# A change to a kernel

A Trainium2 kernel in raw Bass. Each change is traced through the code before it is run; then its result is given, and at the end why.

## The inputs

From the reference program:

~~~python
kernel_name = 'mk_gnn_preln_d4_gnn_r32_1f10a5'
~~~

The reference program's inputs, by name, type and shape:

~~~text
x: float32 [3125, 32]
src: int32 [53125]
dst: int32 [53125]
edge_attr_16: float32 [53125, 16]
edge_type_20: int32 [53125]
L0_gnn_V1: float32 [8, 32, 32]
L0_gnn_a1: float32 [20, 8]
L0_gnn_loop1: float32 [32, 32]
L0_gnn_b1: float32 [32]
L0_gnn_V2: float32 [8, 32, 32]
L0_gnn_a2: float32 [20, 8]
L0_gnn_loop2: float32 [32, 32]
L0_gnn_b2: float32 [32]
L2_gnn_W1f: float32 [80, 64]
L2_gnn_b1f: float32 [64]
L2_gnn_W2f: float32 [64, 32]
L2_gnn_b2f: float32 [32]
L2_gnn_W1b: float32 [80, 64]
L2_gnn_b1b: float32 [64]
L2_gnn_W2b: float32 [64, 32]
L2_gnn_b2b: float32 [32]
L2_gnn_W1n: float32 [64, 64]
L2_gnn_b1n: float32 [64]
L2_gnn_W2n: float32 [64, 32]
L2_gnn_b2n: float32 [32]
L3_gnn_Wq: float32 [32, 32]
L3_gnn_Wk: float32 [32, 32]
L3_gnn_Wv: float32 [32, 32]
L3_gnn_Wo: float32 [32, 32]
~~~

## The kernel

This version passes the check below. Parts that the changes do not touch are left out, as marked.

~~~python
from contextlib import ExitStack
import concourse.bass as bass
from concourse import mybir
ALU = mybir.AluOpType
ACT = mybir.ActivationFunctionType
F32 = mybir.dt.float32
BF16 = mybir.dt.bfloat16
F16 = mybir.dt.float16
I32 = mybir.dt.int32
U32 = mybir.dt.uint32
AX_X = mybir.AxisListType.X
P = 128
N = 3125
E = 53125
R = 20
NBASIS = 8
F = 32
FE = 16
HID = 64
HEADS, DH = 4, 8
LN_EPS = 1e-5
NB = (N + P - 1) // P
NP_ = NB * P
# ... lines 24 to 34 stand in the diff
assert EC % (SG * SB) == 0
QJ = (NB // 4) * P + LAST
NEG = -1.0e30
OW = F + HEADS
BANK = 512
class Steps:
    def __init__(self, eng, sem, base=0):
        self.eng, self.sem, self.base, self.count = eng, sem, base, 0
    def done(self, instruction):
# ... lines 44 to 61 stand in the diff
        return stack.enter_context(nc.sbuf_tensor(name, shape, dt))
    def ps(stack, name, shape, dt=F32):
        return stack.enter_context(nc.psum_tensor(name, shape, dt))
    taken = []
    def sem(stack, name):
        taken.append(stack.enter_context(nc.semaphore(name)))
        return taken[-1]
# ... lines 69 to 79 left out
    with ctx:
# ... lines 81 to 86 left out
        s = {
            "ident": sb(ctx, "ident", [P, P]),
            "identb": sb(ctx, "identb", [P, P], BF16),
            "iota": sb(ctx, "iota", [P, P]),
            "ones": sb(ctx, "ones", [P, P]),
            "x": sb(ctx, "x_nodes", [P, NB * F]),
            "h": sb(ctx, "h_nodes", [P, NB * F]),
            "xc": sb(ctx, "x_centred", [P, NB * F]),
            "sq": sb(ctx, "x_squared", [P, NB * F]),
            "stat": sb(ctx, "ln_stats", [P, 4, NB]),
# ... lines 97 to 102 stand in the diff
        sort_edges(nc, a, s, d, sb, ps, sem)
        relational_layers(nc, a, s, d, sb, ps, sem)
        clear_semaphores()
# ... lines 106 to 113 left out
def sort_edges(nc, a, s, d, sb, ps, sem):
    with ExitStack() as st:
        stage = sb(st, "stage", [EP, EC, REC])
# ... lines 117 to 121 left out
        with ExitStack() as st2:
# ... lines 123 to 130 left out
            tot = sb(st2, "total_counts", [EP, NB])
            toti = sb(st2, "total_counts_int", [EP, NB], I32)
            tiles = sb(st2, "block_tiles", [EP, NB])
            upto = sb(st2, "tiles_up_to_block", [EP, NB])
# ... lines 135 to 151 left out
            with nc.Block() as block:
# ... lines 153 to 165 left out
                def _(pool):
                    pool.memset(s["ident"][:], 0.0).then_inc(consts, 1)
                    pool.memset(s["identb"][:], 0.0).then_inc(consts, 1)
                    pool.memset(s["ones"][:], 1.0).then_inc(consts, 1)
# ... lines 170 to 189 left out
                def _(dve):
# ... lines 191 to 216 left out
                    dve.tensor_tensor(off[:], off[:], run[:, 0:NB], ALU.subtract).then_inc(cols, 1)
# ... lines 218 to 228 left out
                    v.done(dve.scalar_tensor_tensor(out=row[:], in0=tmp2[:], scalar=float(T), in1=tmp[:],
                                                    op0=ALU.mult, op1=ALU.add))
                    dve.wait_ge(cols, 2)
                    v.done(dve.tensor_copy(uptoc[:], pcol[0:NB, 0:1]))
                    dve.wait_ge(consts, 9)
# ... lines 234 to 239 stand in the diff
                def _(pe):
                    pe.wait_ge(consts, 9)
                    pe.wait_ge(counts_ready, 1)
                    pe.matmul(pcnt[:, 0:NB], s["ones"][0:EP, :], cnt[:], start=True, stop=True)
                    pe.matmul(pcnt[:, NB:2 * NB], below[0:EP, :], cnt[:], start=False, stop=True,
                              skip_group_check=True).then_inc(counts_ready, 1)
# ... lines 246 to 251 left out
        with ExitStack() as st2:
# ... lines 253 to 259 left out
            with nc.Block() as block:
                @block.gpsimd
                def _(pool):
                    front["pool"](pool)
                    with pool.Fori(0, EC // (SG * SB)) as it:
                        for g in range(SB):
                            pool.wait_ge(rows_ready, it * SB + g + 1)
                            pool.sem_inc(go, 1)
                            pool.wait_ge(index_ready, it * SB + g + 1)
                            pool.sem_inc(go, 1)
# ... lines 270 to 276 left out
                def _(act):
                    def copies(i, first):
                        for g in range(SB):
                            if not first:
                                act.wait_ge(sent[g], i * (16 * SG))
                            act.copy(sbuf[g][:], stage[:, bass.ds((i * SB + g) * SG, SG), :]).then_inc(rows_ready, 1)
# ... lines 283 to 287 left out
                def _(dve):
                    def copies(i, first):
                        for g in range(SB):
                            if not first:
                                dve.wait_ge(sent[g], i * (16 * SG))
                            dve.tensor_copy(ibuf[g][:], row[:, bass.ds((i * SB + g) * SG, SG)]).then_inc(index_ready, 1)
# ... lines 294 to 303 left out
    with ExitStack() as st:
        f = sb(st, "index_scratch", [P, T])
        back = sem(st, "records_back")
        vs = sem(st, "index_steps")
# ... lines 308 to 319 left out
def norm_vector(dve, s, v, ln_var, ln_std):
# ... lines 321 to 328 left out
    dve.tensor_scalar(stat[:, 1, :], stat[:, 0, :], 1.0 / F, LN_EPS, ALU.mult, ALU.add).then_inc(ln_var, 1)
    dve.wait_ge(ln_std, 1)
    v.done(dve.reciprocal(stat[:, 3, :], stat[:, 2, :]))
    v.done(dve.scalar_tensor_tensor(out=h3, in0=c3, scalar=0.0, in1=bc(3), op0=ALU.max, op1=ALU.mult))
# ... lines 333 to 335 left out
def transpose_nodes(pe, s, pt, h_ready, turned, taken):
    pe.wait_ge(h_ready, 1)
    for c in range((NB + 3) // 4):
        if c >= 2:
            pe.wait_ge(taken, c - 1)
# ... lines 341 to 349 left out
TURNS = (NB + 3) // 4
def table_stage(nc, a, s, d, sb, ps, sem, st, layer):
    half = R * F // 2
# ... lines 353 to 358 left out
    py = [[ps(st, f"p_message{layer}{i}{j}", [P, BANK]) for j in range(2)] for i in range(2)]
    x_in, x_zeroed, w_in, wstep, w_ready = (sem(st, f"{n}{layer}") for n in ("x_in", "x_zeroed", "w_in", "wsteps", "w_ready"))
    h_ready, vs, ln_var, ln_std = (sem(st, f"{n}{layer}") for n in ("h_ready", "vsteps", "ln_var", "ln_std"))
    turned, taken, made = (sem(st, f"{n}{layer}") for n in ("turned", "taken", "messages_made"))
# ... lines 363 to 426 left out
def add_up_pass(nc, s, sb, ps, sem, name, table, index, init, finish):
    with ExitStack() as st:
        rows = [sb(st, f"{name}_rows{b}", [P, G, F]) for b in range(BUFS)]
        ibuf = [sb(st, f"{name}_index{b}", [P, G], U32) for b in range(BUFS)]
        hot = [sb(st, f"{name}_onehot{b}", [P, G, P]) for b in range(BUFS)]
        acc = ps(st, f"{name}_acc", [P, 2 * BANK])
        gathered = [sem(st, f"{name}_gathered{b}") for b in range(BUFS)]
        indexed, hot_ready, used, go = (sem(st, f"{name}_{n}") for n in ("indexed", "onehot_ready", "used", "waits"))
        parts = init(st, acc)
        with nc.Block() as block:
# ... lines 437 to 459 left out
            def _(pe):
                pe.sem_inc(used, BUFS)
                parts["pe"](pe)
                regs = [pe.alloc_register(f"{name}_col{t}") for t in range(G)]
# ... lines 464 to 479 left out
def clear_acc(pe, s, zeros, banks):
    for bank in banks:
        pe.matmul(bank, s["ones"][0:1, :], zeros[0:1, :], start=True, stop=True, skip_group_check=True)
def relational_layers(nc, a, s, d, sb, ps, sem):
# ... lines 484 to 515 left out
    layer(2, lambda st, acc: residual_norm(nc, s, d, sb, ps, sem, "a", acc))
def residual_norm(nc, s, d, sb, ps, sem, tag, acc):
    with ExitStack() as st:
        vs, ln_var, ln_std, h_ready, h_out = (sem(st, f"{n}_{tag}") for n in
                                              ("res_steps", "ln_var", "ln_std", "h_ready", "h_out"))
        with nc.Block() as block:
            @block.vector
            def _(dve):
# ... lines 524 to 526 left out
                dve.sem_inc(h_ready, 1)
# ... lines 528 to 536 left out
def sum_layer(nc, a, s, d, sb, ps, sem):
    with ExitStack() as st0:
        zeros = sb(st0, "sum_zeros", [1, BANK])
# ... lines 540 to 547 left out
        with nc.Block() as block:
            @block.vector
            def _(dve):
                dve.memset(zeros[:], 0.0).then_inc(zeroed, 1)
        add_up_pass(nc, s, sb, ps, sem, "sum", d["nodes"], s["idx_src"], init,
                    lambda st, acc: residual_norm(nc, s, d, sb, ps, sem, "b", acc))
def to_row(ap, n):
# ... lines 555 to 560 stand in the diff
        b2 = sb(st, "flow_b2", [P, 2 * F])
        Wn1 = sb(st, "node_w1", [2 * F, HID])
        bn1 = sb(st, "node_b1", [HID, 1])
# ... lines 564 to 566 left out
        zeros = sb(st, "flow_zeros", [1, BANK])
# ... lines 568 to 570 left out
        with ExitStack() as st2:
# ... lines 572 to 578 left out
            hot = [sb(st2, f"flow_onehot{b}", [P, G, P]) for b in range(BUFS)]
            X = [sb(st2, f"flow_x{b}", [P, G, XW]) for b in range(BUFS)]
            OT = sb(st2, "flow_onehot_turned", [P, G, P])
# ... lines 582 to 584 left out
            rest = [sb(st2, f"flow_rest{b}", [P, G, F]) for b in range(BUFS)]
            parts = [sb(st2, f"flow_parts{b}", [P, G, 3, F], BF16) for b in range(BUFS)]
            S = [sb(st2, f"flow_by_q{b}", [P, G, 3, 4 * F], BF16) for b in range(BUFS)]
            J = [sb(st2, f"flow_onehot_j{b}", [P, G, QJ], BF16) for b in range(BUFS)]
            pOT = ps(st2, "p_onehot_turned", [P, BANK])
            pXT = ps(st2, "p_x_turned", [P, BANK])
            pH = ps(st2, "p_hidden", [P, BANK])
            pQ = ps(st2, "p_dst_rows", [P, BANK])
# ... lines 593 to 599 left out
            with nc.Block() as block:
                @block.sync
                def _(sp):
# ... lines 603 to 610 left out
                    sp.dma_start(b2[:, 0:F], to_row(a["L2_gnn_b2f"], F).to_broadcast([P, F])).then_inc(w_in, 16)
                    sp.dma_start(b2[:, F:2 * F], to_row(a["L2_gnn_b2b"], F).to_broadcast([P, F])).then_inc(w_in, 16)
# ... lines 613 to 625 left out
                def _(dve):
# ... lines 627 to 639 left out
                    for q in range(4):
                        dve.scalar_tensor_tensor(out=qm[:, :, q], in0=sf[:], scalar=float(q), in1=s["rec"][:, :, ONE],
                                                 op0=ALU.is_equal, op1=ALU.mult)
# ... lines 643 to 649 stand in the diff
                            for t in range(G):
                                pool.indirect_dma_start(
                                    out=X[b][:, t, 0:F], out_offset=None, in_=d["nodes"],
                                    in_offset=bass.IndirectOffsetOnAxis(ap=ibuf[b][:, t:t + 1], axis=0))\
                                    .then_inc(gathered[b], 16)
                @block.vector
                def _(dve):
                    MS = 4
                    def indices_and_onehots(i, g, b):
                        dve.wait_ge(used, g + 1)
                        dve.tensor_copy(ibuf[b][:], s["idx_src"][:, bass.ds(g * G, G)]).then_inc(indexed, 1)
# ... lines 661 to 669 left out
                    def messages(i, g, b):
                        v = Steps(dve, ms, g * MS)
                        dve.wait_ge(m_done, g + 1)
                        dve.tensor_tensor(M[b][:], pH[:, 0:2 * G * F].rearrange("p (t f) -> p t f", f=2 * F),
                                          b2[:].unsqueeze(1).to_broadcast([P, G, 2 * F]), ALU.add).then_inc(m_taken, 1)
# ... lines 675 to 681 left out
                        dve.tensor_tensor(parts[b][:, :, 2, :], rest[b][:], parts[b][:, :, 1, :], ALU.subtract)\
                            .then_inc(msg_ready, 1)
                        dve.wait_ge(msg_ready, g + 1)
                        for k in range(3):
                            last = dve.tensor_tensor(
                                S[b][:, :, k, :].rearrange("p t (q f) -> p t q f", q=4),
                                parts[b][:, :, k, :].unsqueeze(2).to_broadcast([P, G, 4, F]),
                                qm[:, bass.ds(g * G, G), :].unsqueeze(3).to_broadcast([P, G, 4, F]), ALU.mult)
                        last.then_inc(s_ready, 1)
                    def step(i, k):
# ... lines 692 to 698 stand in the diff
                        act.wait_ge(xt_done, g + 1)
                        act.copy(X[b][:, :, 2 * F:XW], s["rec"][:, bass.ds(g * G, G), 0:FE + 1]).then_inc(ea_copied, 1)
                    def turned(i, g, b):
                        act.wait_ge(ot_done, g + 1)
                        act.copy(OT[:].rearrange("p t e -> p (t e)"), pOT[:]).then_inc(ot_copied, 1)
# ... lines 704 to 707 left out
                        act.copy(XT[:], pXT[0:XW, :]).then_inc(xt_copied, 1)
                        act.wait_ge(h_done, g + 1)
                        act.activation(H[:], pH[:], ACT.Relu).then_inc(hid_ready, 1)
# ... lines 711 to 717 stand in the diff
                    def col(b, t):
                        return pe.snap(regs[b][t], min_val=0, max_val=(NB - 1) * F)
# ... lines 720 to 748 left out
                    def add_up(i, g, b, t):
                        if t == 0:
                            pe.wait_ge(msg_ready, g + 1)
# ... lines 752 to 762 left out
                    pe.sem_inc(used, BUFS)
                    pe.sem_inc(xt_done, BUFS)
                    pe.sem_inc(m_taken, 1)
                    clear_acc(pe, s, zeros, [x[:, i * BANK:(i + 1) * BANK] for x in (accF, accB) for i in range(2)])
                    def step(i, k):
                        stage(turn_onehots, i, k, 0)
                        stage(add_up, i, k, 2, 0)
                        stage(pick_destinations, i, k, 0)
                        stage(add_up, i, k, 2, 1)
                        stage(turn_inputs, i, k, 0)
                        stage(add_up, i, k, 2, 2)
# ... lines 774 to 780 stand in the diff
            px = [ps(st2, f"p_node{i}", [P, BANK]) for i in range(2)]
            po = ps(st2, "p_node_out", [P, 2 * BANK])
            vs, b_ready, b_turned, b_taken, t_turned, t_taken, h_done, h_ready, o_done, ln_var, ln_std, x_ready, h_out = (
                sem(st2, f"node_{n}") for n in ("steps", "back_ready", "back_turned", "back_taken", "turned", "taken",
                                                "hidden_done", "hidden_ready", "out_done", "ln_var", "ln_std",
                                                "x_ready", "h_out"))
            with nc.Block() as block:
                @block.vector
                def _(dve):
# ... lines 790 to 804 left out
                    dve.wait_ge(o_done, 1)
# ... lines 806 to 817 left out
                def _(pool):
                    pool.memset(HT[HID:HID + 1, :], 1.0).then_inc(x_ready, 1)
                @block.tensor
                def _(pe):
                    pe.wait_ge(b_ready, 1)
                    for c in range(TURNS):
# ... lines 824 to 826 left out
                        pe.transpose(px[c % 2][0:n, 0:P], back[:, c * P:c * P + n], s["ident"][:]).then_inc(b_turned, 1)
                    pe.wait_ge(b_taken, TURNS)
# ... lines 829 to 845 left out
                    pe.wait_ge(h_ready, TURNS)
                    pe.wait_ge(x_ready, 1)
                    for b in range(NB):
                        last = pe.matmul(po[:, b * F:(b + 1) * F], HT[:, b * P:(b + 1) * P], Wn2[:],
                                         start=True, stop=True)
# ... lines 851 to 857 stand in the diff
        w_in = sem(st, "att_weights_in")
# ... lines 859 to 864 stand in the diff
                sem(st2, f"att_{n}") for n in
                ("turned", "taken", "qkv_done", "q_taken", "kv_out", "kv_taken", "h_ready", "w_sent"))
            with nc.Block() as block:
                @block.sync
                def _(sp):
# ... lines 870 to 872 left out
                    sp.wait_ge(kv_taken, TURNS)
# ... lines 874 to 877 left out
                def _(dve):
                    dve.sem_inc(h_ready, 1)
                    copy_transposed(dve, dve.tensor_copy, s, pt, turned, taken)
                    for c in range(TURNS):
                        n = min(4, NB - 4 * c)
                        dve.wait_ge(q_done, c + 1)
# ... lines 884 to 892 stand in the diff
                    pe.wait_ge(taken, TURNS)
                    pe.wait_ge(w_in, 64)
                    for c in range(TURNS):
                        if c >= 2:
                            pe.wait_ge(q_taken, c - 1)
                            pe.wait_ge(kv_taken, c - 1)
                        for b in range(4 * c, min(4 * c + 4, NB)):
                            last = pe.matmul(pp[c % 2][:, 3 * F * (b % 4):3 * F * (b % 4 + 1)],
# ... lines 901 to 910 stand in the diff
            rest = sb(st2, "att_scores_rest", [P, G, HEADS])
# ... lines 912 to 932 stand in the diff
                def _(pool):
                    pool.memset(pick[:], 0.0).then_inc(pre, 1)
                    pool.wait_ge(pre, 1)
                    n = 1
                    for k in range(3):
                        for t in range(G):
                            v = pick[:, t * HEADS:(t + 1) * HEADS, :]
                            pool.affine_select(out=v, in_=v, compare_op=ALU.not_equal, fill=1.0,
                                               base=-((t * 3 + k) * HEADS), pattern=[[-1, HEADS], [0, P]],
                                               channel_multiplier=1).then_inc(pre, 1)
# ... lines 943 to 948 stand in the diff
                    with pool.Fori(0, ROUNDS) as i:
                        for b in range(BUFS):
                            pool.wait_ge(indexed, i * BUFS + b + 1)
                            pool.sem_inc(go, 1)
# ... lines 953 to 958 left out
                def _(dve):
                    VS = 5
                    def indices_and_onehots(i, g, b):
                        dve.wait_ge(o_done, g + 1)
                        dve.tensor_copy(ibuf[b][:], s["idx_src"][:, bass.ds(g * G, G)]).then_inc(indexed, 1)
# ... lines 964 to 967 left out
                    def scores(i, g, b):
# ... lines 969 to 979 left out
                        dve.tensor_tensor(part[b][:, :, 2, :], rest[:], part[b][:, :, 1, :], ALU.subtract)\
                            .then_inc(parts_ready, 1)
                    def maxima(i, g, b):
# ... lines 983 to 1007 stand in the diff
                        act.wait_ge(ot_done, g + 1)
                        flat = lambda x: x[:].rearrange("p t e -> p (t e)")
                        act.copy(flat(OT[b]), pOT[:]).then_inc(ot_copied, 1)
                        act.activation(flat(away[b]), pOT[:], ACT.Identity, scale=-NEG, bias=negb[:, 0:1])\
                            .then_inc(ot_copied, 1)
                    def parts(i, g, b):
                        act.wait_ge(parts_turned, g + 1)
                        act.copy(partT[b][:], pP[0:3 * G * HEADS, 0:P]).then_inc(parts_copied, 1)
                    def exponentials(i, g, b):
# ... lines 1017 to 1023 stand in the diff
                        act.copy(O[:, bass.ds(g * G, G), :].rearrange("p t w -> p (t w)"), pO[:, 0:G * OW])\
                            .then_inc(o_copied, 1)
                    act.sem_inc(max_kept, BUFS)
                    def step(i, k):
                        stage(parts, i, k, 1)
                        stage(exponentials, i, k, 3)
# ... lines 1030 to 1051 stand in the diff
                        pe.sem_inc(go_pe, 1)
                        pe.transpose(pP[0:3 * G * HEADS, 0:P], part[b][:].rearrange("p t k h -> p (t k h)"),
                                     s["identb"][:]).then_inc(parts_turned, 1)
                    def masked_scores(i, g, b, t):
# ... lines 1056 to 1062 stand in the diff
                            last = pe.matmul(r[:, h, :], pick[:, t * HEADS + h, :], partT[b][:],
# ... lines 1064 to 1095 stand in the diff
            dblk = sb(st2, "tile_blocks", [1, T + 1])
            edge = sb(st2, "block_edges", [1, 2 * T])
            m1 = sb(st2, "max_so_far", [P, HEADS, T])
            m2 = sb(st2, "max_of_block", [P, HEADS, T])
            w = sb(st2, "tile_weight", [P, T, HEADS])
# ... lines 1101 to 1121 stand in the diff
                    v.done(dve.tensor_tensor(edge[:, 1:T], dblk[:, 1:T], dblk[:, 0:T - 1], ALU.not_equal))
                    v.done(dve.tensor_scalar(edge[:, 1:T], edge[:, 1:T], NEG, None, ALU.mult))
                    dve.tensor_copy(edge[:, T:2 * T - 1], edge[:, 1:T]).then_inc(e_ready, 1)
# ... lines 1125 to 1130 stand in the diff
                    v.done(last)
                    for h in range(HEADS):
                        last = dve.tensor_tensor_scan(m2[:, h, ::-1], end[:, ::-1], m1[:, h, ::-1], 2 * NEG,
                                                      ALU.add, ALU.max)
                    v.done(last)
                    dve.tensor_tensor(w[:], tmax[:], m2[:].rearrange("p h t -> p t h"), ALU.subtract).then_inc(gap, 1)
# ... lines 1137 to 1147 stand in the diff
                                      a3[:, :, 0:F].rearrange("p b (h e) -> p b h e", e=DH),
                                      den[:].unsqueeze(3).to_broadcast([P, NB, HEADS, DH]), ALU.mult)\
                        .then_inc(att_ready, 1)
                    for c in range(TURNS):
                        n = min(4, NB - 4 * c) * P
                        dve.wait_ge(turned, c + 1)
                        dve.tensor_copy(aT[:, 4 * P * c:4 * P * c + n], pe_[c % 2][0:F, 0:n]).then_inc(taken, 1)
                    dve.wait_ge(o_done, 1)
                    dve.tensor_tensor(s["x"][:], po[:, 0:NB * F], s["x"][:], ALU.add).then_inc(x_ready, 1)
                @block.scalar
                def _(act):
                    act.wait_ge(gap, 1)
                    act.activation(w[:], w[:], ACT.Exp).then_inc(wexp, 1)
# ... lines 1161 to 1182 stand in the diff
                            pe.wait_ge(taken, c - 1)
                        for b in range(4 * c, min(4 * c + 4, NB)):
                            last = pe.transpose(pe_[c % 2][0:F, (b % 4) * P:(b % 4 + 1) * P], att[:, b, :],
                                                s["ident"][:])
                        last.then_inc(turned, 1)
                    pe.wait_ge(taken, TURNS)
# ... lines 1189 to 1191 left out
                    last.then_inc(o_done, 1)
                @block.sync
                def _(sp):
                    sp.wait_ge(x_ready, 1)
                    sp.dma_start(out[0:(NB - 1) * P, :].rearrange("(b p) f -> p b f", p=P),
                                 s["x"][:, 0:(NB - 1) * F].rearrange("p (b f) -> p b f", f=F)).then_inc(x_out, 16)
                    sp.dma_start(out[(NB - 1) * P:N, :], s["x"][0:LAST, (NB - 1) * F:NB * F]).then_inc(x_out, 16)
                    sp.wait_ge(x_out, 32)
# ... lines 1200 to 1217 left out
~~~

## The check

Each version is built for the chip and then run in the instruction-level simulator with its race detector on. The run must end, and the outputs must be finite and agree with the reference within bounds. A version can fail by a data race, a semaphore race, a deadlock, NaN or inf, wrong values, a read of memory that it has not written, or a refusal by the build. The simulator fills memory that was never written with NaN and refuses most reads of bytes that still belong to an earlier tile.

## Change 1, to the kernel above

~~~diff
--- before.py
+++ after.py
@@ -24,11 +24,10 @@
 LAST = N - (NB - 1) * P
 EP, EC = 125, 425
 assert EP * EC == E
-G = 4
+G = 8
 BUFS = 4
 T = ((E - NB) // P + NB + BUFS * G - 1) // (BUFS * G) * (BUFS * G)
-NG = T // G
-ROUNDS = NG // BUFS
+ROUNDS = T // G // BUFS
 ONE, DSTL, SRC, TYPE, REC = FE, FE + 1, FE + 2, FE + 3, FE + 4
 SG = 5
 SB = 5
@@ -44,18 +43,25 @@
         instruction.then_inc(self.sem, 1)
         self.count += 1
         self.eng.wait_ge(self.sem, self.base + self.count)
-def pipeline(eng, step, lag):
+def pipeline(eng, rounds, step, lag):
     for k in range(BUFS):
         step(0, k)
-    with eng.Fori(1, ROUNDS) as i:
+    with eng.Fori(1, rounds) as i:
         for k in range(BUFS):
             step(i, k)
     for k in range(lag):
-        step(ROUNDS, k)
-def stage(function, i, k, behind, *more):
-    i, k = i + (k - behind) // BUFS, (k - behind) % BUFS
-    if not isinstance(i, int) or 0 <= i < ROUNDS:
-        function(i, i * BUFS + k, k, *more)
+        step(rounds, k)
+def stages(rounds):
+    def stage(function, i, k, behind, *more):
+        i, k = i + (k - behind) // BUFS, (k - behind) % BUFS
+        if not isinstance(i, int) or 0 <= i < rounds:
+            function(i, i * BUFS + k, k, *more)
+    return stage
+def split_parts(dve, v, parts, rest, x):
+    v.done(dve.tensor_copy(parts[0], x))
+    v.done(dve.tensor_tensor(rest, x, parts[0], ALU.subtract))
+    v.done(dve.tensor_copy(parts[1], rest))
+    return dve.tensor_tensor(parts[2], rest, parts[1], ALU.subtract)
 def build(nc, a, out):
     ctx = ExitStack()
     def sb(stack, name, shape, dt=F32):
@@ -97,6 +103,8 @@
             "hT": sb(ctx, "h_transposed", [F + 1, NP_]),
             "rec": sb(ctx, "records", [P, T, REC]),
             "dcol": sb(ctx, "dst_columns", [1, 2, T], I32),
+            "last_tile": sb(ctx, "last_tiles", [1, NB], I32),
+            "any_tile": sb(ctx, "any_tiles", [1, NB]),
             "idx_src": sb(ctx, "src_indices", [P, T], U32),
             "idx_msg": sb(ctx, "message_indices", [P, T], U32),
         }
@@ -234,6 +242,9 @@
                     dve.tensor_scalar(past[:], tno[:], uptoc[:, 0:1], None, ALU.is_ge).then_inc(tmap, 1)
                     dve.wait_ge(tmap, 2)
                     v.done(dve.tensor_scalar(dblk[:], pdb[0:1, 0:T], float(NB - 1), None, ALU.min))
+                    dve.tensor_scalar(s["any_tile"][:], tiles[0:1, :], 1.0, None, ALU.min)
+                    v.done(dve.tensor_scalar(tot[0:1, :], upto[0:1, :], -1.0, 0.0, ALU.add, ALU.max))
+                    dve.tensor_scalar(s["last_tile"][:], tot[0:1, :], float(OW), None, ALU.mult)
                     dve.tensor_scalar(s["dcol"][:, 0, :], dblk[:], float(F), None, ALU.mult)
                     dve.tensor_scalar(s["dcol"][:, 1, :], dblk[:], 1.0, None, ALU.mult)
                 @block.tensor
@@ -555,6 +566,9 @@
     return ap.rearrange("(z f) -> z f", z=1)
 def flow_layer(nc, a, s, d, sb, ps, sem):
     XW = 2 * F + FE + 1
+    G = 4
+    rounds = T // G // BUFS
+    stage = stages(rounds)
     with ExitStack() as st:
         W1 = sb(st, "flow_w1", [XW, 2 * HID])
         W2 = sb(st, "flow_w2", [2 * HID, 2 * F])
@@ -643,7 +657,7 @@
             with nc.Block() as block:
                 @block.gpsimd
                 def _(pool):
-                    with pool.Fori(0, ROUNDS) as i:
+                    with pool.Fori(0, rounds) as i:
                         for b in range(BUFS):
                             pool.wait_ge(indexed, i * BUFS + b + 1)
                             pool.sem_inc(go, 1)
@@ -692,7 +706,7 @@
                         stage(messages, i, k, 2)
                         stage(indices_and_onehots, i, k, 0)
                         stage(source_onehots, i, k, 2)
-                    pipeline(dve, step, 2)
+                    pipeline(dve, rounds, step, 2)
                 @block.scalar
                 def _(act):
                     def edges(i, g, b):
@@ -711,7 +725,7 @@
                     def step(i, k):
                         stage(edges, i, k, 0)
                         stage(turned, i, k, 0)
-                    pipeline(act, step, 0)
+                    pipeline(act, rounds, step, 0)
                 @block.tensor
                 def _(pe):
                     regs = [[pe.alloc_register(f"flow_col{b}{t}") for t in range(G)] for b in range(BUFS)]
@@ -774,7 +788,7 @@
                         stage(first_products, i, k, 0)
                         stage(add_up, i, k, 2, 3)
                         stage(second_products, i, k, 0)
-                    pipeline(pe, step, 2)
+                    pipeline(pe, rounds, step, 2)
         with ExitStack() as st2:
             FT = [sb(st2, f"flow_total_turned{i}", [2 * F, 4 * P]) for i in range(2)]
             HT = sb(st2, "node_hidden", [HID + 1, TURNS * 4 * P])
@@ -851,7 +865,7 @@
                     last.then_inc(o_done, 1)
 def attention_layer(nc, a, s, d, out, sb, ps, sem):
     with ExitStack() as st:
-        q = sb(st, "att_q", [P, NB * F])
+        q = sb(st, "att_q_parts", [P, 3, NB * F], BF16)
         Wo = sb(st, "att_wo", [F, F])
         tmax = sb(st, "tile_max", [P, T, HEADS])
         O = sb(st, "tile_sums", [P, T, OW])
@@ -859,6 +873,9 @@
         with ExitStack() as st2:
             Wp = sb(st2, "att_wqkv", [F, 3 * F])
             kv = sb(st2, "att_kv", [P, NB * 2 * F])
+            q32 = sb(st2, "att_q", [P, NB * F])
+            qrest = sb(st2, "att_q_rest", [P, NB * F])
+            qs = sem(st2, "att_q_steps")
             pt = [ps(st2, f"p_att_turn{i}", [P, BANK]) for i in range(2)]
             pp = [ps(st2, f"p_att_qkv{i}", [P, BANK]) for i in range(2)]
             turned, taken, q_done, q_taken, kv_out, kv_taken, h_ready, w_sent = (
@@ -884,9 +901,12 @@
                         dve.tensor_copy(kv[:, 8 * F * c:8 * F * c + 2 * F * n].rearrange("p (b f) -> p b f", b=n),
                                         pp[c % 2][:, 0:3 * F * n].rearrange("p (b f) -> p b f", b=n)[:, :, F:3 * F])\
                             .then_inc(kv_taken, 1)
-                        dve.tensor_scalar(q[:, 4 * F * c:4 * F * c + F * n].rearrange("p (b f) -> p b f", b=n),
+                        dve.tensor_scalar(q32[:, 4 * F * c:4 * F * c + F * n].rearrange("p (b f) -> p b f", b=n),
                                           pp[c % 2][:, 0:3 * F * n].rearrange("p (b f) -> p b f", b=n)[:, :, 0:F],
                                           float(DH) ** -0.5, None, ALU.mult).then_inc(q_taken, 1)
+                    dve.wait_ge(q_taken, TURNS)
+                    v = Steps(dve, qs)
+                    v.done(split_parts(dve, v, [q[:, k, :] for k in range(3)], qrest[:], q32[:]))
                 @block.tensor
                 def _(pe):
                     transpose_nodes(pe, s, pt, h_ready, turned, taken)
@@ -901,10 +921,11 @@
                                              s["hT"][0:F, b * P:(b + 1) * P], Wp[:], start=True, stop=True)
                         last.then_inc(q_done, 1)
         with ExitStack() as st2:
+            PR = 4
             ibuf = [sb(st2, f"att_index{b}", [P, G], U32) for b in range(BUFS)]
-            hot = [sb(st2, f"att_onehot{b}", [P, G, P]) for b in range(BUFS)]
+            hot = [sb(st2, f"att_onehot{b}", [P, G, P], BF16) for b in range(BUFS)]
             KV = [sb(st2, f"att_kv_rows{b}", [P, G, 2 * F]) for b in range(BUFS)]
-            OT = [sb(st2, f"att_onehot_turned{b}", [P, G, P]) for b in range(BUFS)]
+            OT = [sb(st2, f"att_onehot_turned{b}", [P, G, P], BF16) for b in range(BUFS)]
             away = [sb(st2, f"att_mask{b}", [P, G, P], BF16) for b in range(BUFS)]
             prod = sb(st2, "att_products", [P, G, F])
             sc = [sb(st2, f"att_scores{b}", [P, G, HEADS]) for b in range(BUFS)]
@@ -912,21 +933,27 @@
             part = [sb(st2, f"att_score_parts{b}", [P, G, 3, HEADS], BF16) for b in range(BUFS)]
             partT = [sb(st2, f"att_parts_turned{b}", [3 * G * HEADS, P], BF16) for b in range(BUFS)]
             pick = sb(st2, "att_pick", [3 * G * HEADS, G * HEADS, P], BF16)
+            trest = sb(st2, "att_max_rest", [P, G, HEADS])
+            tpart = [sb(st2, f"att_max_parts{b}", [P, 3, G, HEADS], BF16) for b in range(BUFS)]
+            mrest = sb(st2, "att_messages_rest", [P, G, OW])
+            mpart = [sb(st2, f"att_message_parts{b}", [P, 3, G, OW], BF16) for b in range(BUFS)]
             gap = sb(st2, "att_gap", [P, G, HEADS])
             msg = [sb(st2, f"att_messages{b}", [P, G, OW]) for b in range(BUFS)]
             tm = [sb(st2, f"att_tile_max{b}", [P, G, HEADS]) for b in range(BUFS)]
             negb = sb(st2, "att_mask_bias", [P, 1])
-            pOT = ps(st2, "p_att_onehot", [P, BANK])
+            pOT = ps(st2, "p_att_onehot", [P, 2 * BANK], BF16)
             pQ = ps(st2, "p_att_rows", [P, BANK])
             pP = ps(st2, "p_att_parts", [P, 2 * BANK], BF16)
-            pR = [ps(st2, f"p_att_scores{t}", [P, BANK]) for t in range(G)]
+            pR = [ps(st2, f"p_att_scores{t}", [P, BANK]) for t in range(PR)]
             pO = ps(st2, "p_att_sums", [P, BANK])
             (indexed, hot_ready, go, ot_done, ot_copied, q_done, vs, parts_ready, parts_turned, parts_copied,
-             score_done, max_ready, rows_done, gap_ready, e_ready, msg_ready, o_done, o_copied, pre, max_kept, go_pe) = (
+             score_done, max_ready, rows_done, gap_ready, e_ready, msg_ready, o_done, o_copied, pre, max_kept, go_pe,
+             tparts_ready, mparts_ready, ts, mst) = (
                 sem(st2, f"attp_{n}") for n in
                 ("indexed", "hot_ready", "waits", "ot_done", "ot_copied", "q_done", "steps", "parts_ready",
                  "parts_turned", "parts_copied", "score_done", "max_ready", "rows_done", "gap_ready", "e_ready",
-                 "msg_ready", "o_done", "o_copied", "prepared", "max_kept", "tensor_waits"))
+                 "msg_ready", "o_done", "o_copied", "prepared", "max_kept", "tensor_waits",
+                 "max_parts", "message_parts", "max_steps", "message_steps"))
             gathered = [sem(st2, f"att_gathered{b}") for b in range(BUFS)]
             with nc.Block() as block:
                 @block.gpsimd
@@ -943,6 +970,7 @@
                             n += 1
                             pool.wait_ge(pre, n)
                     pool.memset(negb[:], NEG)
+            stage = stages(ROUNDS)
             with nc.Block() as block:
                 @block.gpsimd
                 def _(pool):
@@ -983,25 +1011,34 @@
                         dve.wait_ge(max_kept, g + 1)
                         for t in range(G):
                             dve.wait_ge(score_done, g * G + t + 1)
-                            dve.tensor_reduce(tm[b][:, t, :], pR[t][:].rearrange("p (h e) -> p h e", h=HEADS),
+                            dve.tensor_reduce(tm[b][:, t, :], pR[t % PR][:].rearrange("p (h e) -> p h e", h=HEADS),
                                               AX_X, ALU.max).then_inc(max_ready, 1)
+                    def maxima_parts(i, g, b):
+                        dve.wait_ge(max_ready, g * G + G + PR)
+                        v = Steps(dve, ts, g * 3)
+                        split_parts(dve, v, [tpart[b][:, k] for k in range(3)], trest[:], tm[b][:])\
+                            .then_inc(tparts_ready, 1)
                     def gaps(i, g, b):
                         dve.wait_ge(rows_done, g + 1)
                         dve.tensor_tensor(gap[:], sc[b][:], pO[:, 0:G * HEADS].rearrange("p (t h) -> p t h", h=HEADS),
                                           ALU.subtract).then_inc(gap_ready, 1)
                     def messages(i, g, b):
                         dve.wait_ge(e_ready, g + 1)
-                        dve.tensor_tensor(msg[b][:, :, 0:F].rearrange("p t (h e) -> p t h e", e=DH),
-                                          KV[b][:, :, F:2 * F].rearrange("p t (h e) -> p t h e", e=DH),
-                                          msg[b][:, :, F:OW].unsqueeze(3).to_broadcast([P, G, HEADS, DH]), ALU.mult)\
-                            .then_inc(msg_ready, 1)
+                        v = Steps(dve, mst, g * 4)
+                        v.done(dve.tensor_tensor(msg[b][:, :, 0:F].rearrange("p t (h e) -> p t h e", e=DH),
+                                                 KV[b][:, :, F:2 * F].rearrange("p t (h e) -> p t h e", e=DH),
+                                                 msg[b][:, :, F:OW].unsqueeze(3).to_broadcast([P, G, HEADS, DH]),
+                                                 ALU.mult))
+                        split_parts(dve, v, [mpart[b][:, k] for k in range(3)], mrest[:], msg[b][:])\
+                            .then_inc(mparts_ready, 1)
                     def step(i, k):
                         stage(maxima, i, k, 3)
+                        stage(maxima_parts, i, k, 3)
                         stage(scores, i, k, 1)
                         stage(gaps, i, k, 3)
                         stage(indices_and_onehots, i, k, 0)
                         stage(messages, i, k, 3)
-                    pipeline(dve, step, 3)
+                    pipeline(dve, ROUNDS, step, 3)
                 @block.scalar
                 def _(act):
                     def masks(i, g, b):
@@ -1017,7 +1054,7 @@
                         act.wait_ge(gap_ready, g + 1)
                         act.activation(msg[b][:, :, F:OW], gap[:], ACT.Exp).then_inc(e_ready, 1)
                     def keep_maxima(i, g, b):
-                        act.wait_ge(max_ready, g * G + 2 * G)
+                        act.wait_ge(max_ready, g * G + G + PR)
                         act.copy(tmax[:, bass.ds(g * G, G), :], tm[b][:]).then_inc(max_kept, 1)
                     def keep_sums(i, g, b):
                         act.wait_ge(o_done, g + 1 + BUFS)
@@ -1030,22 +1067,23 @@
                         stage(masks, i, k, 0)
                         stage(keep_maxima, i, k, 3)
                         stage(keep_sums, i, k, 3)
-                    pipeline(act, step, 3)
+                    pipeline(act, ROUNDS, step, 3)
                 @block.tensor
                 def _(pe):
                     regs = [pe.alloc_register(f"att_col{t}") for t in range(G)]
                     def turn_onehots(i, g, b):
                         pe.wait_ge(hot_ready, g + 1)
                         for t in range(G):
-                            last = pe.transpose(pOT[:, t * P:(t + 1) * P], hot[b][:, t, :], s["ident"][:])
+                            last = pe.transpose(pOT[:, t * P:(t + 1) * P], hot[b][:, t, :], s["identb"][:])
                         last.then_inc(ot_done, 1)
                     def pick_q(i, g, b):
                         pe.load(regs, s["dcol"][0:1, 0, bass.ds(g * G, G)])
                         pe.wait_ge(ot_copied, g * 2 + 2)
                         for t in range(G):
                             c = pe.snap(regs[t], min_val=0, max_val=(NB - 1) * F)
-                            last = pe.matmul(pQ[:, t * F:(t + 1) * F], OT[b][:, t, :], q[:, bass.ds(c, F)],
-                                             start=True, stop=True)
+                            for k in range(3):
+                                last = pe.matmul(pQ[:, t * F:(t + 1) * F], OT[b][:, t, :], q[:, k, bass.ds(c, F)],
+                                                 start=(k == 0), stop=(k == 2))
                         last.then_inc(q_done, 1)
                     def turn_parts(i, g, b):
                         pe.wait_ge(parts_ready, g + 1)
@@ -1056,7 +1094,7 @@
                         if t == 0:
                             pe.wait_ge(parts_copied, g + 1)
                         pe.wait_ge(max_ready, g * G + t + 1)
-                        r = pR[t][:].rearrange("p (h e) -> p h e", h=HEADS)
+                        r = pR[t % PR][:].rearrange("p (h e) -> p h e", h=HEADS)
                         pe.matmul(r, s["identb"][:], away[b][:, t, :].unsqueeze(1).to_broadcast([P, HEADS, P]),
                                   start=True, stop=False, skip_group_check=True)
                         for h in range(HEADS):
@@ -1064,32 +1102,35 @@
                                              start=False, stop=True, skip_group_check=True)
                         last.then_inc(score_done, 1)
                     def pick_maxima(i, g, b):
-                        pe.wait_ge(max_ready, g * G + 2 * G)
+                        pe.wait_ge(tparts_ready, g + 1)
                         pe.wait_ge(o_copied, g + 1)
                         for t in range(G):
-                            last = pe.matmul(pO[:, t * HEADS:(t + 1) * HEADS], OT[b][:, t, :],
-                                             tm[b][:, t, :], start=True, stop=True)
+                            for k in range(3):
+                                last = pe.matmul(pO[:, t * HEADS:(t + 1) * HEADS], OT[b][:, t, :],
+                                                 tpart[b][:, k, t, :], start=(k == 0), stop=(k == 2))
                         last.then_inc(rows_done, 1)
                     def add_up(i, g, b):
-                        pe.wait_ge(msg_ready, g + 1)
-                        for t in range(G):
-                            last = pe.matmul(pO[:, t * OW:(t + 1) * OW], hot[b][:, t, :], msg[b][:, t, :],
-                                             start=True, stop=True)
+                        pe.wait_ge(mparts_ready, g + 1)
+                        for t in range(G):
+                            for k in range(3):
+                                last = pe.matmul(pO[:, t * OW:(t + 1) * OW], hot[b][:, t, :], mpart[b][:, k, t, :],
+                                                 start=(k == 0), stop=(k == 2))
                         last.then_inc(o_done, 1)
                     pe.sem_inc(o_done, BUFS)
                     pe.sem_inc(o_copied, 1)
-                    pe.sem_inc(max_ready, G)
+                    pe.sem_inc(max_ready, PR)
                     def step(i, k):
-                        stage(masked_scores, i, k, 2, 0)
-                        stage(masked_scores, i, k, 2, 1)
                         stage(pick_q, i, k, 1)
-                        stage(masked_scores, i, k, 2, 2)
+                        for t in range(PR, G):
+                            stage(masked_scores, i, k, 3, t)
+                        for t in range(PR - 1):
+                            stage(masked_scores, i, k, 2, t)
                         stage(pick_maxima, i, k, 3)
-                        stage(masked_scores, i, k, 2, 3)
+                        stage(masked_scores, i, k, 2, PR - 1)
                         stage(turn_parts, i, k, 1)
                         stage(turn_onehots, i, k, 0)
                         stage(add_up, i, k, 3)
-                    pipeline(pe, step, 3)
+                    pipeline(pe, ROUNDS, step, 3)
         with ExitStack() as st2:
             begin = sb(st2, "block_begins", [P, T])
             end = sb(st2, "block_ends", [P, T])
@@ -1101,21 +1142,21 @@
             den = sb(st2, "softmax_sum", [P, NB, HEADS])
             att = sb(st2, "attended", [P, NB, F])
             aT = sb(st2, "attended_turned", [F, NP_])
-            zeros = sb(st2, "att_zeros", [1, BANK])
-            acc = ps(st2, "att_acc", [P, 4 * BANK])
+            keep = sb(st2, "block_goes_on", [P, T])
+            anyt = sb(st2, "any_tile_rows", [P, NB])
+            a3 = sb(st2, "block_sums", [P, NB, OW])
+            pa = ps(st2, "p_any_tile", [P, BANK])
             pe_ = [ps(st2, f"p_att_t{i}", [P, BANK]) for i in range(2)]
             po = ps(st2, "p_att_out", [P, 2 * BANK])
-            vs, e_ready, rep, gap, wexp, weighed, summed, att_ready, turned, taken, o_done, x_ready, x_out = (
+            vs, e_ready, rep, gap, wexp, att_ready, turned, taken, o_done, x_ready, x_out = (
                 sem(st2, f"join_{n}") for n in ("steps", "edges_ready", "replicated", "gap_ready", "exp_ready",
-                                                "weighed", "summed", "att_ready", "turned", "taken", "out_done",
+                                                "att_ready", "turned", "taken", "out_done",
                                                 "x_ready", "x_out"))
-            A = 16
             O4 = O[:, :, 0:F].rearrange("p t (h e) -> p t h e", e=DH)
             with nc.Block() as block:
                 @block.vector
                 def _(dve):
                     v = Steps(dve, vs)
-                    v.done(dve.memset(zeros[:], 0.0))
                     v.done(dve.tensor_tensor(s["x"][:], s["x"][:], s["h"][:], ALU.add))
                     v.done(dve.tensor_copy(dblk[:, 0:T], s["dcol"][:, 1, :]))
                     v.done(dve.memset(edge[:], NEG))
@@ -1125,6 +1166,8 @@
                     dve.wait_ge(rep, 1)
                     v.done(dve.tensor_copy(begin[:], po[:, 0:T]))
                     v.done(dve.tensor_copy(end[:], po[:, BANK:BANK + T]))
+                    v.done(dve.tensor_scalar(keep[:], begin[:], 0.0, None, ALU.is_equal))
+                    v.done(dve.tensor_copy(anyt[:], pa[:, 0:NB]))
                     tb = lambda x, h: x[:, h, :]
                     for h in range(HEADS):
                         last = dve.tensor_tensor_scan(m1[:, h, :], begin[:], tmax[:, :, h], 2 * NEG, ALU.add, ALU.max)
@@ -1137,11 +1180,19 @@
                     dve.wait_ge(wexp, 1)
                     for lo in range(0, T, T // 2):
                         sl = slice(lo, lo + T // 2)
-                        v.done(dve.tensor_tensor(O4[:, sl], O4[:, sl], w[:, sl].unsqueeze(3)
-                                                 .to_broadcast([P, T // 2, HEADS, DH]), ALU.mult))
-                        dve.tensor_tensor(O[:, sl, F:OW], O[:, sl, F:OW], w[:, sl], ALU.mult).then_inc(weighed, 1)
-                    dve.wait_ge(summed, 1)
-                    a3 = acc[:, 0:NB * 2 * F].rearrange("p (b f) -> p b f", f=2 * F)
+                        dve.tensor_tensor(O4[:, sl], O4[:, sl], w[:, sl].unsqueeze(3)
+                                          .to_broadcast([P, T // 2, HEADS, DH]), ALU.mult)
+                        v.done(dve.tensor_tensor(O[:, sl, F:OW], O[:, sl, F:OW], w[:, sl], ALU.mult))
+                    for c in range(OW):
+                        last = dve.tensor_tensor_scan(O[:, :, c], keep[:], O[:, :, c], 0.0, ALU.mult, ALU.add)
+                    v.done(last)
+                    regs = [dve.alloc_register(f"last_tile{r}") for r in range(NB)]
+                    dve.load(regs, s["last_tile"][:])
+                    flat = O[:].rearrange("p t w -> p (t w)")
+                    for b in range(NB):
+                        at = dve.snap(regs[b], min_val=0, max_val=(T - 1) * OW)
+                        last = dve.tensor_scalar(a3[:, b, :], flat[:, bass.ds(at, OW)], anyt[:, b:b + 1], None, ALU.mult)
+                    v.done(last)
                     v.done(dve.tensor_scalar(den[:], a3[:, :, F:OW], 1.0e-16, None, ALU.max))
                     v.done(dve.reciprocal(den[:], den[:]))
                     dve.tensor_tensor(att[:].rearrange("p b (h e) -> p b h e", e=DH),
@@ -1161,22 +1212,10 @@
                 @block.tensor
                 def _(pe):
                     pe.wait_ge(e_ready, 1)
+                    pe.matmul(pa[:, 0:NB], s["ones"][0:1, :], s["any_tile"][:], start=True, stop=True)
                     pe.matmul(po[:, 0:T], s["ones"][0:1, :], edge[:, 0:T], start=True, stop=True)
                     pe.matmul(po[:, BANK:BANK + T], s["ones"][0:1, :], edge[:, T:2 * T], start=True, stop=True)\
                         .then_inc(rep, 1)
-                    clear_acc(pe, s, zeros, [acc[:, i * BANK:(i + 1) * BANK] for i in range(4)])
-                    regs = [pe.alloc_register(f"join_col{t}") for t in range(G)]
-                    for half in range(2):
-                        pe.wait_ge(weighed, half + 1)
-                        with pe.Fori(half * (NG // 2), (half + 1) * (NG // 2)) as g:
-                            pe.load(regs, s["dcol"][0:1, 0, bass.ds(g * G, G)])
-                            for t in range(G):
-                                c = pe.snap(regs[t], min_val=0, max_val=(NB - 1) * F)
-                                pe.matmul(acc[:, bass.ds(c * 2, OW)], s["ident"][:],
-                                          O[:, bass.ds(g * G + t, 1), :].rearrange("p t w -> p (t w)"),
-                                          start=False, stop=True, skip_group_check=True)
-                    pe.matmul(pe_[0][0:1, 0:1], s["ones"][0:1, 0:1], s["ones"][0:1, 0:1], start=True, stop=True)\
-                        .then_inc(summed, 1)
                     pe.wait_ge(att_ready, 1)
                     for c in range(TURNS):
                         if c >= 2:
~~~

### Trace

1. Hunks in order.
 - Constants: `G` 4→8, `NG` dropped, `ROUNDS = T // G // BUFS`.
 - `pipeline` takes `rounds`; `stages` and `split_parts` are new.
 - New `last_tile` (I32) and `any_tile`, both [1,25], written at the end of the sort from `tiles`, `upto` and `tot`.
 - Flow layer: local `G = 4`, own `rounds` and `stage`.
 - Attention projection: `q` becomes three bf16 parts, with `q32`, `qrest`, `qs`.
 - Attention pipeline: `hot`, `OT`, `pOT` become bf16; `pR` is cycled by `PR = 4`; new `tpart`, `mpart`, `trest`, `mrest` and four semaphores; PE order changed.
 - Join: PE accumulation in `acc` is replaced by DVE scans over `O`, a register load of 25 offsets, and `a3`, `keep`, `anyt`, `pa`.

2. Sizes. 53100//128 = 414. With G=8, (414+25+31)//32*32 = 448; with G=4, (414+25+15)//16*16 = 448. T does not move. ROUNDS is 14 and flow `rounds` is 28. Tiles really used are at most 439.

3. PSUM. Attention: `pOT` 1024 bf16 = 2048 B = 1 bank, `pQ` 1, `pP` 1, `pR` 4, `pO` 1: exactly 8. `pO` needs 8*36 = 288 columns, `pQ` 256, `pP` 3*8*4 = 96 partitions. Join: 1+2+2 = 5 banks.

4. SBUF, pipeline block. Shared: 1792 (ident, identb, iota, ones) + 12800 + 400 + 12800 + 35840 + 3584 + 200 + 3584 = 71000. Outer attention: 4800+128+7168+64512 = 76608. Inner: 128 + 8192*4 (`hot`,`KV`,`OT`,`away`) + 1024+512+128+768+1024 + 8192 (`pick`) + 128+768+1152+6912 + 128+4608+512+4 = 58756. The total is 206364 B against about 208 KiB, leaving about 6,400 B. The join's inner tiles are 52360 B, smaller.

5. PE order at step s: `pick_q(s-1)`, `masked_scores(s-3, 4..7)`, `masked_scores(s-2, 0..2)`, `pick_maxima(s-3)`, `masked_scores(s-2, 3)`, `turn_parts(s-1)`, `turn_onehots(s)`, `add_up(s-3)`. Scores thus go g:0..3, g:4..7, g+1:0..3, matching the DVE order. Is a `pR` bank overwritten early? `pe.wait_ge(max_ready, g * G + t + 1)` with a preset of 4: g=0,t=3 needs 4, passes; g=0,t=4 needs 5, so one reduction, that of tile 0 in `pR[0]`. Middle: g=20,t=2 needs 163, or 159 reductions, tile index 158 = group 19 t=6, bank 2. Right bank each time.

6. Can step 5 deadlock? DVE step s starts with `maxima(s-3)`, whose tiles 0..3 were scored at PE step s-1. PE then scores 4..7 as banks free. `pick_q(s-1)` precedes these and needs `ot_copied` from ACT step s-1, which needs `gaps(s-4)` from DVE step s-1, fed by PE step s-1. DVE step s-1 ends with `messages(s-4)`, fed by that ACT step's `exponentials`. `add_up(s-3)` needs `messages(s-3)`, which sits behind `indices_and_onehots(s)`; that needs only `add_up(s-4)`. `turn_onehots(s)` needs `hot_ready(s)`, issued before `messages`. No cycle. Last: s=58 runs group 55 tiles 4..7 and its `add_up`; 56 groups complete.

7. Buffer reuse.
 - `away[b]`: last read at PE step g+3; ACT rewrites it after `ot_done` of g+4, which follows on PE.
 - `pOT`: `turn_onehots(s)` follows `pick_q(s-1)`, which waited `ot_copied` 2(s-1)+2.
 - `pP`: `turn_parts(s-1)` follows `masked_scores(s-2,0)`, which waited `parts_copied`.
 - `tpart[b]`: rewritten after DVE passed `rows_done` for g-4.
 - `mpart[b]`: for g=55, `indices_and_onehots(55)` waited `o_done` 56, preset 4, so `add_up(51)` is finished.
 - `msg[b]`: its reader is now DVE; ACT writes after `gap_ready(g)`, later on the same FIFO engine than the split of g-4.
 - `pO`: `pick_maxima(g)` waits `o_copied` g+1, preset 1, so `keep_sums(g-1)` is done.

8. Semaphore counts. `keep_maxima` and `maxima_parts` wait `g*8+12` = 4 + 8(g+1). `ts` moves 3 per group and matches `Steps(dve, ts, g * 3)`. `mst` moves 1+3 = 4, matching `g * 4`. `qs` only runs once. `max_kept` has preset 4 and is unchanged.

9. Accumulation flags. `start=(k == 0)` clears the bank's bits for each t, as the Trainium skill's PSUM page describes. Does that ruin earlier t? Each t's three products finish before the next start, and data stays; nothing adds to them later. Transposes write bf16 into a bf16 tile from bf16 data with `identb`, 128 elements at 256 B steps, so every pair is an aligned word.

10. Values. Three bf16 parts carry roughly an fp32 mantissa; one-hots are exact in bf16. `tm` of about -1e30 splits finitely and is multiplied by 0. The mask `1*1e30 - 1e30` is 0. `pick` has 32 picks with row (t*3+k)*4+h, the same order as `p t k h`.

11. Sort hunk. `upto` must be inclusive: `past` is `is_ge` of the tile number against `uptoc`, and its sum is the block, so upto-1 is the last tile. Maximum 438*36 = 15768 is below the snap bound 447*36. The float product is exact. `tot[0:1]` is overwritten late, on the DVE that appears to have used it; its earlier reads are not printed. The block end orders `last_tile` and `any_tile` before the join.

12. Join scan. `edge[0]` = NEG and interior equal tiles give -0, so `keep` is 0 at each start and 1 inside (-0 equals 0). `keep*state + O` restarts per block. Column writes touch the element just read. Padding tiles 439..447 follow block 24's last real tile and are not picked. An empty block reads another tile, but `anyt` 0 zeroes it; its denominator becomes 1e-16, finite. The first multiply in each half has no own wait, but the one behind it on the FIFO engine has. Scans wait on `v.done`, and the 25 copies wait on the scans.

13. Removed `weighed` and `summed`: their DVE and PE users are gone together. `pa` is written before the matmul that raises `rep`; PE completes matmuls in order, so `anyt` is safe. `po` is rewritten only after `taken` reaches TURNS, later than the copies of `begin` and `end`.

14. Is the register use buildable? DVE allocates 25 and snaps each; PE goes to 8 per add-up pass and 8 in attention. The Trainium skill does not say how many there are. The bodies of `add_up_pass` that use `G`, and any further use of `NG`, are left out.

15. Weighing: no printed line shows a fault. The riskiest new access is PE overwriting `pR[t % PR]` mid-group, closed by `pe.wait_ge(max_ready, g * G + t + 1)` with the preset `PR`. The remaining doubt is a build refusal over registers. The forecast is a pass.

Verdict before the run: it passes the check (chance of passing: 77 in 100).

### Result

The version passed the check.

## Why change 1 passed

A near version deadlocked:

~~~text
DeadlockException: Deadlock detected!
simulate(): machine quiescent with 54 timeline(s) still parked — deadlock:
  core 0 I-6299: parked on SemWait { wait: SyncWait { sync_type: semaphore, id: 240, ant_name: Some("attp_indexed"), wait_mode: sem_ge_reg, wait_value: None, wait_reg: Some("Pool_tmp_6296") }, receive_overhead_ns: 8 }
  core 0 I-6423: parked on SemWait { wait: SyncWait { sync_type: semaphore, id: 252, ant_name: Some("attp_rows_done"), wait_mode: sem_ge_imm, wait_value: Some(1), wait_reg: None }, receive_overhead_ns: 7 }
[cut]
~~~

From that version to this one:

~~~diff
--- before.py
+++ after.py
@@ -1121,11 +1121,11 @@
                     pe.sem_inc(max_ready, PR)
                     def step(i, k):
-                        for t in range(PR):
-                            stage(masked_scores, i, k, 2, t)
                         stage(pick_q, i, k, 1)
-                        for t in range(PR, G - 1):
+                        for t in range(PR, G):
+                            stage(masked_scores, i, k, 3, t)
+                        for t in range(PR - 1):
                             stage(masked_scores, i, k, 2, t)
                         stage(pick_maxima, i, k, 3)
-                        stage(masked_scores, i, k, 2, G - 1)
+                        stage(masked_scores, i, k, 2, PR - 1)
                         stage(turn_parts, i, k, 1)
                         stage(turn_onehots, i, k, 0)
~~~

The place most exposed to failure is the split of eight score tiles over four `pR` banks. Tiles 4..7 of a group can be scored only after DVE has reduced tiles of the same group, because of `pe.wait_ge(max_ready, g * G + t + 1)` and the preset `PR`.

In the near version PE step 3 reaches `masked_scores` for group 1, tile 4, before `pick_maxima` for group 0. It needs `max_ready` 13, that is 9 reductions, and group 0 supplies 8. The ninth is in DVE step 4. DVE is still in step 3, in `gaps` of group 0, waiting for `rows_done` 1, which that later `pick_maxima` raises. The message shows `attp_rows_done` parked at 1. The Pool wait on `attp_indexed` is likely the consequence, since `indices_and_onehots` comes after `gaps`. The PE wait itself is not among the printed lines of the message; it follows from the code.

Here `stage(masked_scores, i, k, 3, t)` delays tiles 4..7 by one step. At step s they need reductions of group s-3, which open DVE step s. Tiles 0..3 of group s-2 need at most all reductions of group s-3. Nothing before `pick_maxima(s-3)` then waits on work behind `gaps(s-3)`. The rule comes from the waits and the program order in the code, and the message agrees.

The trace in hindsight. Step 6 decided it: it put `maxima(s-3)` at the head of DVE step s, tiles 4..7 at PE step s, and fed `gaps(s-4)` from PE step s-1, which excludes the near version's cycle. Step 5 supplies the bank counts (163 needed, 159 reductions, bank 2), and they recount correctly, as does the 206364 B of step 4. Step 6 leaves out the `q_done` link from `pick_q(s-1)` to `scores(s-1)`, whose waits are in left-out lines. Steps 11 and 14 lean on unprinted lines: the inclusive `upto`, the use of `tot`, the `add_up_pass` bodies. The pass settles that the build accepts the 25 DVE registers and finds enough space. How the kernel behaves on a chip is not run.

To carry over. When a group has more tiles than PSUM banks, trace for each bank-reuse wait which consumer instruction frees the bank, and check that neither it nor anything queued ahead of it on its engine waits, directly or through another engine, on an instruction placed later on the waiting engine.
